# A change to a kernel

A Trainium2 kernel in raw Bass. Each change is traced through the code before it is run; then its result is given, and at the end why.

## The inputs

The reference program's inputs, by name, type and shape:

~~~text
L0_attn_x: float32 [8, 256, 256]
L0_attn_Wq: float32 [256, 2048]
L0_attn_bq: float32 [2048]
L0_attn_Wk: float32 [256, 512]
L0_attn_bk: float32 [512]
L0_attn_Wv: float32 [256, 512]
L0_attn_bv: float32 [512]
L0_attn_Wo: float32 [2048, 256]
L0_attn_bo: float32 [256]
L0_ffn_router_w: float32 [64, 256]
L0_ffn_w1: float32 [64, 96, 256]
L0_ffn_v1: float32 [64, 96, 256]
L0_ffn_w2: float32 [64, 96, 256]
~~~

## The kernel

This version passes the check below. Parts that the changes do not touch are left out, as marked.

~~~python
import concourse.bass as bass
from concourse import mybir
from contextlib import ExitStack, contextmanager
import numpy as np
B, S, D = 8, 256, 256
P = 128
T = B * S
TILES = T // P
KD = D // P
H, DH, KV = 16, 128, 4
G = H // KV
E, F, C = 64, 96, 32
EG = 4
GROUPS = E // EG
ROW = D + E
BLOCKS = 4
BT = T // BLOCKS
EPS = 1e-5
SCALE = 1.0 / float(np.sqrt(DH))
LOWEST = -3.0e38
ROOT_BITS = float(0x5f3759df)
STEPS = 16
WORK_PER_BLOCK = KV * (G + 1) + KD + STEPS + 4 + 2
CHUNK = 256
CHUNKS = T // CHUNK
PARTS = 4
PG = GROUPS // PARTS
SPLITS = KD + 2 + 2
class Tally:
    def __init__(self, sem):
        self.sem, self.fixed, self.turn = sem, 0, None
    def add(self, n=1):
        self.fixed += n
        return self.now()
    def now(self, back=0):
        value = self.fixed - back
        return value if self.turn is None else self.turn + value
@contextmanager
def turns(engine, count, rates):
    with engine.Fori(0, count) as i:
        before = [t.fixed for t, _ in rates]
        for t, per in rates:
            t.turn = i * per
        yield i
        for (t, per), was in zip(rates, before):
            assert t.fixed - was == per, (t.fixed - was, per)
    for t, per in rates:
        t.fixed += per * (count - 1)
        t.turn = None
def macaron_kernel(nc, x_in, wq_in, bq_in, wk_in, bk_in, wv_in, bv_in, wo_in, bo_in, router_in, up_in, down_in, out):
    f32, f32r, i32, u32 = mybir.dt.float32, mybir.dt.float32r, mybir.dt.int32, mybir.dt.uint32
    ALU, ACT, AX = mybir.AluOpType, mybir.ActivationFunctionType, mybir.AxisListType
    ds = bass.ds
    table = nc.dram_tensor("token_table", (T + 1, ROW), f32).ap()
    ctx = ExitStack()
    with ctx:
        def sem(name):
            return ctx.enter_context(nc.semaphore(name))
        def sb(stack, name, shape, dt=f32):
            return stack.enter_context(nc.sbuf_tensor(name, shape, dt))
        x = sb(ctx, "x", [P, TILES, D])
        ident = sb(ctx, "ident", [P, P])
        token_of_column = sb(ctx, "token_of_column", [P, CHUNK])
        token_i32 = sb(ctx, "token_i32", [P, CHUNK], i32)
        quadrant = sb(ctx, "quadrant", [P, EG])
        router_w = sb(ctx, "router_w", [P, KD, E])
        bq = sb(ctx, "bq", [P, H])
        bk = sb(ctx, "bk", [P, KV])
        bv = sb(ctx, "bv", [P, KV])
        bo = sb(ctx, "bo", [P, KD])
        warmed = sb(ctx, "warmed", [P, 1])
        stats = sb(ctx, "stats", [P, TILES, 6])
        ln = sb(ctx, "ln", [P, 6, TILES])
        mean, rstd = ln[:, 0, :], ln[:, 1, :]
        slot_token = sb(ctx, "slot_token", [P, GROUPS])
        slot_index = sb(ctx, "slot_index", [P, GROUPS], u32)
        slot_weight = sb(ctx, "slot_weight", [P, GROUPS])
        held_token = sb(ctx, "held_token", [P, GROUPS])
        last_token = sb(ctx, "last_token", [P, 2])
        limit = sb(ctx, "limit", [1, 1], i32)
        zero_row = sb(ctx, "zero_row", [1, ROW])
        UP, DOWN = EG * KD * 2 * F, EG * D
        def homes(stack, name, count):
            ups, downs = sb(stack, f"up_{name}", [P, count, UP]), sb(stack, f"down_{name}", [F, count, DOWN])
            return [(ups[:, n, :].rearrange("p (j k f) -> p j k f", j=EG, k=KD), downs[:, n, :].rearrange("f (j d) -> f j d", j=EG),
                     sem(f"loaded_{name}{n}")) for n in range(count)]
        with ExitStack() as lent:
            homes_q = homes(lent, "q", 4)
        wq = [sb(ctx, f"wq_{n}", [P, KD, H * DH], f32r) for n in ("hi", "lo")]
        wk = [sb(ctx, f"wk_{n}", [P, KD, KV * DH], f32r) for n in ("hi", "lo")]
        wv = [sb(ctx, f"wv_{n}", [P, KD, KV * DH], f32r) for n in ("hi", "lo")]
        with ExitStack() as lent:
            homes_o = homes(lent, "o", 3)
        wo = [sb(ctx, f"wo_{n}", [P, H, D], f32r) for n in ("hi", "lo")]
        moe = ExitStack()
        with moe:
            with ExitStack() as ring:
                homes_r = homes(ring, "r", 3)
            with ExitStack() as ring:
                onehot = sb(ring, "onehot", [P, PARTS, PG, CHUNK], f32r)
                sb(ring, "rest_of_homes", [P, 3 * (UP + DOWN) - GROUPS * CHUNK])
                router = ExitStack()
                with router:
                    xn = sb(router, "xn", [P, TILES, D])
                    xnT = sb(router, "xnT", [P, 2, 2, KD, P])
# ... lines 106 to 108 left out
                    struck = sb(router, "struck", [P, TILES, E])
                    chosen = sb(router, "chosen", [P, TILES // 2, 2, E])
                    expw = sb(router, "expw", [P, TILES, E])
                    wsum = sb(router, "wsum", [P, 2, TILES])
                    exp8 = sb(router, "exp8", [P, TILES, 8])
                    key_i32 = sb(router, "key_i32", [P, T // 2], i32)
                    key_of_column = sb(router, "key_of_column", [P, T // 2])
                    keys = sb(router, "keys", [P, T // 2])
                    best = sb(router, "best", [P, C])
                    merged = sb(router, "merged", [E, 2 * C])
                    slot_keys = sb(router, "slot_keys", [E, C])
                    pieces = [sb(router, f"piece{n}", [P, 2048]) for n in range(3)]
                experts = ExitStack()
                with experts:
                    slots = sb(experts, "slots", [P, 4, ROW])
                    slotsT = sb(experts, "slotsT", [P, 2, KD, P])
                    gate = sb(experts, "gate", [P, 2, F])
                    hidden = sb(experts, "hidden", [P, 2, F])
                    hiddenT = sb(experts, "hiddenT", [F, 2, P])
                    weight4 = sb(experts, "weight4", [P, 2, EG])
                    y_parts = sb(experts, "y_parts", [P, GROUPS, 2, D], f32r)
                    with ExitStack() as ring:
                        homes_e = homes(ring, "e", 3)
                    sumT = sb(experts, "sumT", [P, KD, T])
                    wo_piece = sb(experts, "wo_piece", [P, 2048])
                    sb(experts, "rest_of_homes_e", [P, 3 * (UP + DOWN) - KD * T - 2048])
        with ExitStack() as attention:
            xn4 = sb(attention, "xn4", [P, 4, D])
            xT = [sb(attention, f"xT_{n}", [P, KD, BT], f32r) for n in ("hi", "lo")]
            q = [sb(attention, f"q_{n}", [P, 2, G, BT], f32r) for n in ("hi", "lo")]
            k = [sb(attention, f"k_{n}", [P, 2, BT], f32r) for n in ("hi", "lo")]
            v = [sb(attention, f"v_{n}", [P, 4, KV * DH], f32r) for n in ("hi", "lo")]
            probs = sb(attention, "probs", [P, 2, 4, S])
            probsT = [sb(attention, f"probsT_{n}", [P, 2, 2, S], f32r) for n in ("hi", "lo")]
            o = [sb(attention, f"o_{n}", [P, 2, 2, S], f32r) for n in ("hi", "lo")]
            yT = sb(attention, "yT", [P, KD, BT])
            negmax = sb(attention, "negmax", [P, 2, 4])
            rowsum = sb(attention, "rowsum", [P, 2, 4])
            rowinv = sb(attention, "rowinv", [P, 2, 4])
        bank = [ctx.enter_context(nc.psum_tensor(f"bank{n}", [P, 512], f32)) for n in range(8)]
        sums_ps = [[bank[4], bank[6], bank[7], bank[3]], [bank[0], bank[1], bank[2], bank[5]]]
        scores_ps, probsT_ps, work_ps, out_ps = bank[0:2], bank[2:4], bank[4:6], bank[6:8]
        x_loaded = [sem(f"x_loaded{n}") for n in range(4)]
        small_loaded = sem("small_loaded")
        piece_loaded = [sem(f"piece_loaded{n}") for n in range(5)]
        weights_high = sem("weights_high")
        weights_split = sem("weights_split")
        bq_scaled = sem("bq_scaled")
        constants = sem("constants")
        key_raw = sem("key_raw")
        key_ready = sem("key_ready")
        setup_link = sem("setup_link")
        link = sem("dve_link")
        zero_stored = sem("zero_stored")
        xn_ready = sem("xn_ready")
# ... lines 164 to 170 left out
        shifted = sem("shifted")
        exps = sem("exps")
        chosen_ready = sem("chosen_ready")
        scaled_ready = sem("scaled_ready")
        shifted8 = sem("shifted8")
        winv_ready = sem("winv_ready")
        weights_ready = sem("weights_ready")
        chosenT_raw = sem("chosenT_raw")
        first_ready = sem("first_ready")
        slot_raw = sem("slot_raw")
        slot_ready = sem("slot_ready")
        table_written = sem("table_written")
        gathered = [sem(f"gathered{n}") for n in range(4)]
        slotsT_raw = sem("slotsT_raw")
        slotsT_ready = sem("slotsT_ready")
        up_done = sem("up_done")
        gate_ready = sem("gate_ready")
        hidden_ready = sem("hidden_ready")
        hiddenT_raw = sem("hiddenT_raw")
        hiddenT_ready = sem("hiddenT_ready")
        down_done = sem("down_done")
        weight_ready = sem("weight_ready")
        y_high = sem("y_high")
        down_free = sem("down_free")
        onehot_free = [sem(f"onehot_free{n}") for n in range(2)]
# ... lines 196 to 225 left out
        AHEAD = [len(homes_r + homes_o), len(homes_q + homes_r + homes_o)]
        last_of_e = [max(g for g in range(GROUPS) if layer_homes[layer][g] in homes_e) for layer in range(2)]
        def home(layer, g):
            return layer_homes[layer][g]
        def loads_before(layer, g):
            place = home(layer, g)[2]
            return sum(home(l, n)[2] is place for l in range(2) for n in range(GROUPS) if (l, n) <= (layer, g))
        def halves(t, n):
            return [w[:, n * H // 2:(n + 1) * H // 2, :] for w in t]
        splits = [(pieces[kd][:], wq_in[kd * P:kd * P + P, :], [(pieces[kd][:], *[w[:, kd, :] for w in wq])], SCALE) for kd in range(KD)]
        both = pieces[2][:].rearrange("p (w k n) -> p w k n", w=2, k=KD)
        splits.append((None, None, [(both[:, n], *[w[:] for w in t]) for n, t in enumerate((wk, wv))], 1.0))
        wide = wo_piece[:].rearrange("p (h d) -> p h d", d=D)
        for n in range(2):
            splits.append((wide, wo_in[n * T // 2:(n + 1) * T // 2, :].rearrange("(h p) d -> p h d", p=P),
                           [(wide, *halves(wo, n))], 1.0))
        def place(n):
            return n // 4 % KV, n % 4 // 2, n % 2
        first_fills = [("xT", 0, 0), ("xT", 1, 0), ("k", 0, 0), ("q", 0, 0), ("q", 1, 0), ("v", 0, 0),
                       ("v", 1, 0), ("q", 2, 0), ("q", 3, 0)]
        SCORES_AT = 6
        def fills(n, last):
            if last and n >= 12:
                return []
            kv = (n // 4 + 1) % KV
            r = n % 4
            more = [("k", 0, kv), ("q", 0, kv)] if r == 0 else [("q", r, kv)]
            if n == 11 and not last:
                more += [("xT", h, 0) for h in range(KD)]
            tile = {14: 0, 15: 1, 0: 2, 16: 2, 1: 3}.get(n)
            if tile is not None:
                more.append(("v", tile, 0))
            return more
        def each_chunk(engine, most, run):
            def two(pair):
                for n in range(2):
                    c = pair * 2 + n
                    with engine.If(most >= c * CHUNK):
                        run(c, bank[n])
            two(0)
            with engine.If(most >= 2 * CHUNK):
                with engine.Fori(1, CHUNKS // 2) as pair:
                    two(pair)
        block = ctx.enter_context(nc.Block())
        @block.sync
        def _(sp):
            for n in range(4):
                sp.dma_start(x[:, 4 * n:4 * n + 4, :],
                             x_in[512 * n:512 * n + 512, :].rearrange("(a p) d -> p a d", p=P)).then_inc(x_loaded[n], 16)
            for dst, src in ((router_w, router_in), (bq, bq_in), (bk, bk_in), (bv, bv_in), (bo, bo_in)):
                sp.dma_start(dst[:], src).then_inc(small_loaded, 16)
            for n in range(KD):
                sp.dma_start(splits[n][0], splits[n][1]).then_inc(piece_loaded[n], 16)
            for n, src in enumerate((wk_in, wv_in)):
                sp.dma_start(both[:, n], src.rearrange("(k p) n -> p k n", p=P)).then_inc(piece_loaded[2], 16)
            xn_seen, weights_seen, downs_seen = Tally(xn_ready), Tally(weights_ready), Tally(down_done)
            def load(layer, g):
                up_home, down_home, loaded = home(layer, g)
                sp.dma_start(up_home, up_in[g * P:g * P + P, :].rearrange("p (j k f) -> p j k f", j=EG, k=KD)).then_inc(loaded, 16)
                sp.dma_start(down_home, down_in[g * F:g * F + F, :].rearrange("f (j d) -> f j d", j=EG)).then_inc(loaded, 16)
            def expert_layer(layer):
                rows = table[0:T, :].rearrange("(h p b) e -> h p b e", h=2, p=P)
                for n in range(4):
                    sp.wait_ge(xn_ready, xn_seen.add(4))
                    for half in range(2):
                        sp.dma_start(rows[half, :, 2 * n:2 * n + 2, 0:D],
                                     xn[:, 4 * n + half:4 * n + half + 3:2, :]).then_inc(table_written, 16)
                sp.wait_ge(weights_ready, weights_seen.add())
                for half in range(2):
                    sp.dma_start(rows[half, :, :, D:ROW],
                                 expw[:, half:TILES:2, :]).then_inc(table_written, 16)
                sp.wait_ge(slot_ready, 2 * layer + 2)
                if layer == 0:
                    sp.wait_ge(weights_split, 4)
                sp.wait_ge(gathered[3], 16 * (GROUPS // 4 * layer + 1))
                groups, loads = ((5, 4), (2, 1))[layer]
                before = downs_seen.now()
                for g in range(AHEAD[layer], GROUPS):
                    earlier = [n for n in range(g) if home(layer, n) is home(layer, g)]
                    after = max([(g - AHEAD[layer]) * groups // loads] + [n + 1 for n in earlier])
                    if after:
                        sp.wait_ge(down_done, before + after)
                    if layer == 0 and g == GROUPS - 3:
                        assert earlier[-1] >= last_of_e[0]
                        sp.dma_start(splits[3][0], splits[3][1]).then_inc(piece_loaded[3], 16)
                    load(layer, g)
                downs_seen.add(GROUPS)
            for g in range(AHEAD[0]):
                load(0, g)
            expert_layer(0)
            sp.wait_ge(weights_split, 5)
            sp.dma_start(splits[4][0], splits[4][1]).then_inc(piece_loaded[4], 16)
            sp.wait_ge(work_ready, len(first_fills) + len(fills(0, False)) + 1 + (BLOCKS - 1) * (WORK_PER_BLOCK - 2)
                       + sum(len(fills(n, True)) + 1 for n in range(1, 11)) + len(fills(11, True)))
            for g in range(len(homes_q)):
                load(1, g)
            sp.wait_ge(attention_done, 1)
            for g in range(len(homes_q), AHEAD[1]):
                load(1, g)
            expert_layer(1)
            sp.wait_ge(limit_ready, 2)
            most = nc.sync.value_load(limit[0:1, 0:1], min_val=0, max_val=T)
            with nc.sync.If(most >= T // 2):
                sp.wait_ge(late_final[1], B // 2)
            result = out.rearrange("(b h p) d -> h p b d", h=2, p=P)
            sp.dma_start(result[1], x[:, 1:TILES:2, :]).then_inc(out_stored, 16)
            for m in range(B // 2):
                sp.wait_ge(x_final, B // 2 + m + 1)
                sp.dma_start(result[0, :, 2 * m:2 * m + 2, :], x[:, 4 * m:4 * m + 3:2, :]).then_inc(out_stored, 16)
            sp.wait_ge(out_stored, 16 * (1 + B // 2))
        @block.gpsimd
        def _(pool):
            nc.gpsimd.memset(ident[:], 0.0).then_inc(setup_link, 1)
            nc.gpsimd.iota(token_i32[:], pattern=[[1, CHUNK]], base=0, channel_multiplier=0).then_inc(setup_link, 1)
            nc.gpsimd.memset(zero_row[:], 0.0).then_inc(setup_link, 1)
            pool.wait_ge(setup_link, 3)
            nc.gpsimd.affine_select(out=ident[:], in_=ident[:], compare_op=ALU.not_equal, fill=1.0, base=0,
                                    pattern=[[-1, P]], channel_multiplier=1).then_inc(constants, 1)
            nc.gpsimd.tensor_copy(token_of_column[:], token_i32[:]).then_inc(constants, 1)
            pool.wait_ge(constants, 2)
            pool.dma_start(table[T:T + 1, :], zero_row[0:1, :]).then_inc(zero_stored, 16)
            raw, tops, exp_seen = Tally(key_raw), Tally(top8_ready), Tally(exps)
            scales = Tally(scaled_ready)
            masks, inv, slot_seen = Tally(chosen_ready), Tally(winv_ready), Tally(slot_ready)
            written = Tally(table_written)
            moved, weighed = Tally(slotsT_raw), Tally(weight_ready)
            def expert_layer(layer):
                for half in range(2):
                    nc.gpsimd.iota(key_i32[64 * half:64 * half + 64, :], pattern=[[-1, 4], [-1024, 2], [-8, P]],
                                    base=T - 4 * half, channel_multiplier=0).then_inc(key_raw, 1)
                    pool.wait_ge(key_raw, raw.add())
                nc.gpsimd.tensor_copy(key_of_column[:], key_i32[:]).then_inc(key_ready, 1)
                pool.wait_ge(top8_ready, tops.add(4))
                nc.gpsimd.tensor_tensor(expw[:], logits[:], top8[:, :, 0:1].to_broadcast([P, TILES, E]),
                                        ALU.subtract).then_inc(shifted, 1)
                pool.wait_ge(exps, exp_seen.add(2))
                pool.wait_ge(winv_ready, inv.add())
                nc.gpsimd.tensor_tensor(expw[:], expw[:], wsum[:, 1, :].unsqueeze(2).to_broadcast([P, TILES, E]),
                                        ALU.mult).then_inc(scaled_ready, 1)
                pool.wait_ge(chosen_ready, masks.add(4))
                pool.wait_ge(scaled_ready, scales.add())
                nc.gpsimd.tensor_tensor(
                    expw[:].rearrange("p (h i) e -> p h i e", h=2), expw[:].rearrange("p (h i) e -> p h i e", h=2),
                    chosen[:].rearrange("p i h e -> p h i e"), ALU.mult).then_inc(weights_ready, 1)
                pool.wait_ge(slot_ready, slot_seen.add(2))
                pool.wait_ge(table_written, written.add(160))
                pool.wait_ge(zero_stored, 16)
                for g in range(GROUPS):
                    if g >= 4:
                        pool.wait_ge(slotsT_raw, moved.add())
                        pool.wait_ge(weight_ready, weighed.add())
                    nc.gpsimd.indirect_dma_start(
                        out=slots[:, g % 4, :], out_offset=None, in_=table[:, :],
                        in_offset=bass.IndirectOffsetOnAxis(ap=slot_index[:, g:g + 1], axis=0),
                    ).then_inc(gathered[g % 4], 16)
                moved.add(4)
                weighed.add(4)
                pool.wait_ge(down_done, GROUPS * layer + last_of_e[layer] + 1)
                nc.gpsimd.memset(sumT[:], 0.0).then_inc(sumT_zeroed, 1)
            def split_low(n):
                for m, (whole, hi, lo) in enumerate(splits[n][2]):
                    pool.wait_ge(weights_high, sum(len(p[2]) for p in splits[:n]) + m + 1)
                    nc.gpsimd.tensor_tensor(lo, whole, hi.bitcast(f32), ALU.subtract).then_inc(weights_split, 1)
            expert_layer(0)
            for n in range(3, 5):
                split_low(n)
            pool.wait_ge(attention_done, 1)
            expert_layer(1)
        @block.scalar
        def _(act):
            xnT_seen, logits_seen, shift_seen = Tally(xnT_raw), Tally(logits_raw), Tally(shifted)
            logitsT_seen = Tally(logitsT_raw)
            sT_seen, up_seen, hT_seen, down_seen = Tally(slotsT_raw), Tally(up_done), Tally(hiddenT_raw), Tally(down_done)
            weight_seen = Tally(weight_ready)
            def slot_step(s, parity, nxt, cur, prev):
                if prev:
                    act.wait_ge(hiddenT_raw, hT_seen.add())
                    nc.scalar.copy(hiddenT[:, 1 - parity, :], bank[5 - parity][0:F, 0:P]).then_inc(hiddenT_ready, 1)
                if nxt:
                    act.wait_ge(slotsT_raw, sT_seen.add())
                    nc.scalar.copy(slotsT[:, 1 - parity, :, :].rearrange("p k t -> p (k t)"),
                                   bank[1 - parity][:, 0:KD * P]).then_inc(slotsT_ready, 1)
                if cur:
                    act.wait_ge(up_done, up_seen.add())
                    nc.scalar.activation(gate[:, parity, :], bank[2 + parity][:, 0:F], ACT.Silu).then_inc(gate_ready, 1)
                if prev:
                    act.wait_ge(weight_ready, weight_seen.add())
                    act.wait_ge(down_done, down_seen.add())
                    nc.scalar.activation(y_parts[:, ds(s - 1, 1), 0, :].rearrange("p a d -> p (a d)"), bank[7 - parity][:, 0:D],
                                         ACT.Identity, scale=slot_weight[:, ds(s - 1, 1)]).then_inc(y_high, 1)
            def warm(function):
                nc.scalar.activation(warmed[:], bo[:, 0:1], function)
            def expert_layer(layer):
                if layer == 0:
                    warm(ACT.Exp)
                def copies(i, parity, before=True):
                    for pair in range(2):
                        act.wait_ge(xnT_raw, xnT_seen.add())
                        nc.scalar.copy(xnT[:, pair].rearrange("p t k c -> p (t k c)"), bank[pair][:]).then_inc(xnT_ready, 1)
                    if before:
                        copy_logits(i - 1)
                    act.wait_ge(logitsT_raw, logitsT_seen.add())
                    nc.scalar.copy(logitsT[:], bank[3 + parity][0:E, :]).then_inc(logitsT_ready, 1)
                def copy_logits(i):
                    act.wait_ge(logits_raw, logits_seen.add())
                    nc.scalar.copy(logits[:, 4 * i:4 * i + 4, :].rearrange("p t e -> p (t e)"),
                                   bank[2][:, 0:4 * E]).then_inc(logits_ready, 1)
                for i in range(4):
                    copies(i, i % 2, i > 0)
                copy_logits(3)
                if layer == 0:
                    split_high(2)
                act.wait_ge(shifted8, layer + 1)
                nc.scalar.activation(exp8[:], exp8[:], ACT.Exp).then_inc(exps, 1)
                act.wait_ge(shifted, shift_seen.add())
                nc.scalar.activation(expw[:], expw[:], ACT.Exp).then_inc(exps, 1)
                warm(ACT.Silu)
                act.wait_ge(slotsT_raw, sT_seen.add())
                nc.scalar.copy(slotsT[:, 0, :, :].rearrange("p k t -> p (k t)"), bank[0][:, 0:KD * P]).then_inc(slotsT_ready, 1)
                slot_step(0, 0, True, True, False)
                with turns(nc.scalar, 3, [(hT_seen, 4), (sT_seen, 4), (up_seen, 4), (weight_seen, 4), (down_seen, 4)]) as i:
                    for u in range(4):
                        slot_step(i * 4 + 1 + u, (1 + u) % 2, True, True, True)
                for s in range(13, GROUPS + 1):
                    slot_step(s, s % 2, s < GROUPS - 1, s < GROUPS, True)
                if layer == 0:
                    split_high(3)
                act.wait_ge(limit_ready, layer + 1)
                act.wait_ge(sumT_zeroed, layer + 1)
                most = nc.scalar.value_load(limit[0:1, 0:1], min_val=0, max_val=T)
                def keep(c, sums):
                    act.wait_ge(onehot_free[layer], c * PARTS + 2 * PARTS)
                    nc.scalar.copy(sumT[:, :, c * CHUNK:c * CHUNK + CHUNK] if isinstance(c, int) else
                                   sumT[:, :, ds(c * CHUNK, CHUNK)],
                                   sums[:].rearrange("p (k t) -> p k t", k=KD)).then_inc(sum_free[layer], 1)
                each_chunk(nc.scalar, most, keep)
                nc.scalar.drain().then_inc(sumT_ready, 1)
            def split_high(n):
                act.wait_ge(piece_loaded[n], 16 * (2 if splits[n][0] is None else 1))
                for whole, hi, _ in splits[n][2]:
                    nc.scalar.activation(hi, whole, ACT.Copy, scale=splits[n][3]).then_inc(weights_high, 1)
# ... lines 467 to 472 left out
            uses = [0]
            def take_high(dst, bias=None):
                act.wait_ge(work_ready, work_seen.add())
                src = work_ps[uses[0] % 2]
                uses[0] += 1
                src = src[:] if dst.ndim == 2 else src[:].rearrange("p (h s) -> p h s", h=2)
                if bias is None:
                    nc.scalar.copy(dst, src).then_inc(work_high, 1)
                else:
                    nc.scalar.activation(dst, src, ACT.Identity, bias=bias).then_inc(work_high, 1)
            def take_fill(what, n, kv):
                if what == "k":
                    take_high(k[0][:, kv % 2, :], bk[:, kv:kv + 1])
                elif what == "q":
                    take_high(q[0][:, kv % 2, n, :], bq[:, G * kv + n:G * kv + n + 1])
                else:
                    take_high((xT if what == "xT" else v)[0][:, n, :])
            def exps_of(n, head):
                act.wait_ge(scores_ready, scores_seen.add())
                act.wait_ge(negmax_ready, max_seen.add())
                for qt in range(2):
                    t = 2 * head + qt
                    nc.scalar.activation(probs[:, n % 2, t, :], scores_ps[head][:, qt * S:qt * S + S], ACT.Exp,
                                         bias=negmax[:, n % 2, t:t + 1],
                                         accum_out=rowsum[:, n % 2, t:t + 1]).then_inc(exp_ready, 1)
            def output():
                act.wait_ge(y_raw, y_seen.add())
                for d in range(KD):
                    nc.scalar.activation(yT[:, d, :], out_ps[d][:], ACT.Identity, bias=bo[:, d:d + 1]).then_inc(yT_ready, 1)
# ... lines 502 to 538 left out
        def _(dve):
            linked = Tally(link)
            def tie(ins):
                ins.then_inc(link, 1)
                dve.wait_ge(link, linked.add())
            nc.vector.sem_inc(down_free, 2)
            tie(nc.vector.memset(quadrant[:], 0.0))
# ... lines 546 to 556 left out
            def spread(tiles):
                for a in tiles:
                    last = nc.vector.bn_stats(stats[:, a, :], x[:, a, :])
                return last
            def moment_steps(a, b):
                even, odd = stats[:, a:b, 1], stats[:, a:b, 4]
                mean_, rstd_, half_gap, gap2, var = (ln[:, n, a:b] for n in range(5))
                def after_last(op, *args):
                    dve.wait_ge(link, linked.now())
                    op(*args).then_inc(link, 1)
                    linked.add()
# ... lines 568 to 580 left out
            def moments(a, b):
                for step in moment_steps(a, b):
                    step()
                dve.wait_ge(link, linked.now())
            def normalise(a, b):
                for a in range(a, b):
                    nc.vector.tensor_scalar(xn[:, a, :], x[:, a, :], mean[:, a:a + 1], rstd[:, a:a + 1],
                                            ALU.subtract, ALU.mult).then_inc(xn_ready, 1)
            def slot_step(s, parity, u, cur, prev):
                if cur:
                    dve.wait_ge(gathered[u], arrived[u].add(16))
                    tie(nc.vector.tensor_tensor(weight4[:, parity, :], slots[:, u, ds(s + D, EG, step=GROUPS)],
                                                quadrant[:], ALU.mult))
                    nc.vector.tensor_reduce(slot_weight[:, ds(s, 1)], weight4[:, parity, :], AX.X, ALU.add).then_inc(weight_ready, 1)
                    dve.wait_ge(gate_ready, gates_seen.add())
                    nc.vector.tensor_tensor(hidden[:, parity, :], gate[:, parity, :], bank[2 + parity][:, F:2 * F],
                                            ALU.mult).then_inc(hidden_ready, 1)
                if prev:
                    dve.wait_ge(y_high, high_seen.add())
                    nc.vector.scalar_tensor_tensor(
                        y_parts[:, ds(s - 1, 1), 1, :].rearrange("p a d -> p (a d)"), bank[7 - parity][:, 0:D],
                        slot_weight[:, ds(s - 1, 1)],
                        y_parts[:, ds(s - 1, 1), 0, :].rearrange("p a d -> p (a d)").bitcast(f32),
                        ALU.mult, ALU.subtract).then_inc(down_free, 1)
            def expert_layer(layer):
                for n in range(4):
# ... lines 607 to 617 left out
                    nc.vector.tensor_scalar(chosen[:, n % 2 * 4:n % 2 * 4 + 4, n // 2, :], struck[:, 4 * n:4 * n + 4, :],
                                            0.99 * LOWEST, None, ALU.is_lt).then_inc(chosen_ready, 1)
                dve.wait_ge(key_ready, key_seen.add())
                for n in range(2):
# ... lines 622 to 625 left out
                for n in range(C // 8):
# ... lines 627 to 629 left out
                    if n == 0:
                        dve.wait_ge(exps, 2 * layer + 1)
                        tie(nc.vector.tensor_reduce(wsum[:, 0, :], exp8[:], AX.X, ALU.add))
                        tie(nc.vector.reciprocal(wsum[:, 1, :], wsum[:, 0, :]))
                        nc.vector.tensor_scalar(wsum[:, 1, :], wsum[:, 1, :], 0.5, None, ALU.mult).then_inc(winv_ready, 1)
                nc.vector.tensor_copy(merged[:, 0:C], best[0:E, :])
                tie(nc.vector.tensor_copy(merged[:, C:2 * C], best[E:P, :]))
# ... lines 637 to 642 left out
                dve.wait_ge(slot_raw, slot_seen.add())
                for dst in (slot_token, slot_index):
                    nc.vector.tensor_scalar(dst[:], bank[4][:, 0:GROUPS], -1.0, float(T), ALU.mult, ALU.add).then_inc(slot_ready, 1)
                dve.wait_ge(slot_ready, 2 * layer + 2)
                tie(nc.vector.scalar_tensor_tensor(held_token[:], slot_token[:], float(T), slot_token[:], ALU.is_lt, ALU.mult))
                nc.vector.tensor_reduce(last_token[:, 0:1], held_token[:], AX.X, ALU.max).then_inc(last_token_ready, 1)
                if layer == 0:
                    split_low(2)
                slot_step(0, 0, 0, True, False)
                dve.wait_ge(last_token_raw, layer + 1)
                tie(nc.vector.reduce_max(last_token[0:1, 1:2], bank[5][0:1, 0:P], AX.X))
                nc.vector.tensor_copy(limit[:], last_token[0:1, 1:2]).then_inc(limit_ready, 1)
                with turns(nc.vector, 3, [(linked, 4), (gates_seen, 4), (high_seen, 4)] + [(t, 16) for t in arrived]) as i:
                    for u in range(4):
                        slot_step(i * 4 + 1 + u, (1 + u) % 2, (1 + u) % 4, True, True)
                for s in range(13, GROUPS + 1):
                    slot_step(s, s % 2, s % 4, s < GROUPS, True)
                dve.wait_ge(limit_ready, layer + 1)
                most = nc.vector.value_load(limit[0:1, 0:1], min_val=0, max_val=T)
                def mark(c, _):
                    dve.wait_ge(sum_link[layer], c + 1)
                    for part in range(PARTS):
                        dve.wait_ge(onehot_free[layer], c * PARTS + part + 1)
                        nc.vector.tensor_tensor(
                            onehot[:, part, :, :], token_of_column[:].unsqueeze(1).to_broadcast([P, PG, CHUNK]),
                            slot_token[:, PG * part:PG * part + PG].unsqueeze(2).to_broadcast([P, PG, CHUNK]),
                            ALU.is_equal).then_inc(onehot_ready[layer], 1)
                    dve.wait_ge(onehot_ready[layer], c * PARTS + PARTS)
                    nc.vector.tensor_scalar(slot_token[:], slot_token[:], -float(CHUNK), None,
                                            ALU.add).then_inc(sum_link[layer], 1)
                each_chunk(nc.vector, most, mark)
                with nc.vector.If(most >= T // 2):
                    for m in range(B // 2):
                        dve.wait_ge(late_raw[layer], m + 1)
# ... lines 677 to 679 left out
            def add_sums(half, m):
                xa = x[:, 4 * m + half:4 * m + half + 3:2, :]
                return nc.vector.tensor_tensor(xa, xa, sums_ps[half][m][:].rearrange("p (a d) -> p a d", a=2), ALU.add)
            def add_early(m):
                dve.wait_ge(sums_raw, sums_seen.add())
                add_sums(0, m).then_inc(x_final, 1)
            def split_low(n):
                dve.wait_ge(weights_high, sum(len(p[2]) for p in splits[:n + 1]))
                for whole, hi, lo in splits[n][2]:
                    nc.vector.scalar_tensor_tensor(lo, whole, splits[n][3], hi.bitcast(f32), ALU.mult,
                                                   ALU.subtract).then_inc(weights_split, 1)
            def first_keys(n):
                return slot_keys[:, 8 * n:8 * n + 8]
# ... lines 693 to 712 left out
            dve.wait_ge(small_loaded, 80)
            nc.vector.tensor_scalar(bq[:], bq[:], SCALE, None, ALU.mult).then_inc(bq_scaled, 1)
            dve.wait_ge(bq_scaled, 1)
            high_work, pT_high = Tally(work_high), Tally(probsT_high)
            scores_seen, exp_seen, y_seen = Tally(scores_ready), Tally(exp_ready), Tally(y_ready)
            uses, taken = [0], Tally(work_taken)
            def normalise_tokens(i):
                for t in range(4):
                    a = i * 4 + t if isinstance(i, int) else i * 4 + (t + 4)
                    last = nc.vector.tensor_scalar(xn4[:, t, :], x[:, ds(a, 1), :].rearrange("p a d -> p (a d)"),
                                                   mean[:, ds(a, 1)], rstd[:, ds(a, 1)], ALU.subtract, ALU.mult)
                last.then_inc(xn4_ready, 1)
            def take_low(hi, lo, bias=None):
                dve.wait_ge(work_high, high_work.add())
                src = work_ps[uses[0] % 2]
                uses[0] += 1
                src = src[:] if hi.ndim == 2 else src[:].rearrange("p (h s) -> p h s", h=2)
                if bias is None:
                    nc.vector.tensor_tensor(lo, src, hi.bitcast(f32), ALU.subtract).then_inc(work_taken, 1)
                else:
                    nc.vector.scalar_tensor_tensor(lo, src, bias, hi.bitcast(f32), ALU.add, ALU.subtract).then_inc(work_taken, 1)
                taken.add()
            def take_fill(what, n, kv):
                if what == "k":
                    take_low(*[t[:, kv % 2, :] for t in k], bk[:, kv:kv + 1])
                elif what == "q":
                    take_low(*[t[:, kv % 2, n, :] for t in q], bq[:, G * kv + n:G * kv + n + 1])
                else:
                    take_low(*[t[:, n, :] for t in (xT if what == "xT" else v)])
            def maxima(n):
                for head in range(2):
                    dve.wait_ge(scores_ready, scores_seen.add())
                    nc.vector.reduce_max(negmax[:, n % 2, 2 * head:2 * head + 2],
                                         scores_ps[head][:].rearrange("p (t s) -> p t s", t=2), AX.X,
                                         negate=True).then_inc(negmax_ready, 1)
            def normalise_probs(n):
                dve.wait_ge(exp_ready, exp_seen.add(4))
                tie(nc.vector.reciprocal(rowinv[:, n % 2, :], rowsum[:, n % 2, :]))
                for t in range(4):
                    last = nc.vector.tensor_scalar(probs[:, n % 2, t, :], probs[:, n % 2, t, :],
                                                   rowinv[:, n % 2, t:t + 1], None, ALU.mult)
                last.then_inc(probs_ready, 1)
# ... lines 755 to 767 left out
            def chores(count):
                while between and count:
                    between.pop(0)()
                    count -= 1
            def step(n, i=None, last=False):
                kv, bb, hp = place(n)
                if not (last and n == 15):
# ... lines 775 to 807 left out
            while between:
                between.pop(0)()
            with turns(nc.vector, BLOCKS - 1, [(linked, 16), (high_work, WORK_PER_BLOCK - 2), (taken, WORK_PER_BLOCK), (pT_high, 32),
                                               (scores_seen, 32), (exp_seen, 64), (y_seen, 2)]) as i:
                for n in range(1, STEPS + 1):
                    step(n, i)
            for n in range(1, STEPS):
                step(n, last=True)
            moments(0, TILES - 4)
            last = output(BLOCKS - 1)
# ... lines 818 to 826 left out
        def _(pe):
            mm = nc.tensor.matmul
            xn_seen, xnT_seen, logits_taken = Tally(xn_ready), Tally(xnT_ready), Tally(logits_ready)
            chosen_seen, keys_seen = Tally(chosen_ready), Tally(first_ready)
            arrived = [Tally(s) for s in gathered]
            sT_seen, hidden_seen, hT_seen = Tally(slotsT_ready), Tally(hidden_ready), Tally(hiddenT_ready)
            free_seen, logitsT_seen = Tally(down_free), Tally(logitsT_ready)
            def transpose_slots(s, parity, u):
                pe.wait_ge(gathered[u], arrived[u].add(16))
                for kd in range(KD):
                    last = nc.tensor.transpose(bank[parity][:, kd * P:kd * P + P],
                                               slots[:, u, kd * P:kd * P + P], ident[:])
                last.then_inc(slotsT_raw, 1)
            def slot_step(layer, s, parity, nxt, cur, prev):
                if prev:
                    pe.wait_ge(hidden_ready, hidden_seen.add())
                    nc.tensor.transpose(bank[5 - parity][0:F, 0:P], hidden[:, 1 - parity, :], ident[:]).then_inc(hiddenT_raw, 1)
                if nxt:
                    transpose_slots(s + 1, 1 - parity, (s + 1) % 4)
                if cur:
                    pe.wait_ge(slotsT_ready, sT_seen.add())
                    up_home, _, loaded = home(layer, s)
                    pe.wait_ge(loaded, 32 * loads_before(layer, s))
                    for kd in range(KD):
                        for j in range(EG):
                            last = mm(bank[2 + parity][32 * j:32 * j + 32, 0:2 * F], slotsT[:, parity, kd, 32 * j:32 * j + 32],
                                      up_home[:, j, kd, :], start=kd == 0, stop=kd == KD - 1, tile_position=(0, 32 * j))
                    last.then_inc(up_done, 1)
                if prev:
                    pe.wait_ge(hiddenT_ready, hT_seen.add())
                    down_home = home(layer, s - 1)[1]
                    pe.wait_ge(down_free, free_seen.add())
                    for j in range(EG):
                        last = mm(bank[7 - parity][32 * j:32 * j + 32, 0:D], hiddenT[:, 1 - parity, 32 * j:32 * j + 32],
                                  down_home[:, j, :], start=True, stop=True, tile_position=(0, 32 * j))
                    last.then_inc(down_done, 1)
            def expert_layer(layer):
                def logits_of(n):
                    pe.wait_ge(logitsT_ready, logitsT_seen.add())
                    if logits_taken.now() > 0:
                        pe.wait_ge(logits_ready, logits_taken.now())
                    for t in range(4):
                        last = nc.tensor.transpose(bank[2][:, t * E:t * E + E], logitsT[:, t * P:t * P + P], ident[0:E, 0:E])
                    last.then_inc(logits_raw, 1)
                    logits_taken.add()
                def transpose_tokens(u):
                    pe.wait_ge(xn_ready, xn_seen.add(2))
                    for t in range(2):
                        for kd in range(KD):
                            c = (2 * t + kd) * P
                            last = nc.tensor.transpose(bank[u % 2][:, c:c + P], xn[:, 2 * u + t, kd * P:kd * P + P], ident[:])
                    last.then_inc(xnT_raw, 1)
# ... lines 879 to 913 left out
                def sum_chunk(c, sums):
                    pe.wait_ge(sum_free[layer], c + 1)
                    for part in range(PARTS):
                        pe.wait_ge(onehot_ready[layer], c * PARTS + part + 1)
                        for g in range(PG):
                            for low in range(2):
                                for kd in range(KD):
                                    last = mm(sums[:, kd * CHUNK:kd * CHUNK + CHUNK],
                                              y_parts[:, PG * part + g, low, kd * P:kd * P + P], onehot[:, part, g, :],
                                              start=part == g == low == kd == 0,
                                              stop=low == 1 and PG * part + g == GROUPS - 1, skip_group_check=True)
                        last.then_inc(onehot_free[layer], 1)
# ... lines 926 to 928 left out
                def back(half, signal):
                    for m in range(B // 2):
                        for n in range(2):
                            for kd in range(KD):
                                c = n * D + kd * P
                                last = nc.tensor.transpose(sums_ps[half][m][:, c:c + P], columns[:, kd, half, 2 * m + n, :], ident[:])
                        last.then_inc(signal, 1)
                with nc.tensor.If(most >= T // 2):
                    back(1, late_raw[layer])
                back(0, sums_raw)
            pe.wait_ge(constants, 2)
            pe.wait_ge(small_loaded, 80)
            expert_layer(0)
# ... lines 942 to 945 left out
            def work(*needed):
                back = min([1] + [uses[0] - last_use[what] for what in needed])
                if issued.turn is not None or issued.fixed > back:
                    pe.wait_ge(work_taken, issued.now(back=back))
                issued.add()
                uses[0] += 1
                return work_ps[(uses[0] - 1) % 2]
            def three(dst, w, m, start, stop, shared=False):
                mm(dst, w[0], m[0], start=start, stop=False, skip_group_check=shared)
                mm(dst, w[0], m[1], start=False, stop=False, skip_group_check=shared)
                return mm(dst, w[1], m[0], start=False, stop=stop, skip_group_check=shared)
            def on_chip(what):
                pe.wait_ge(work_taken, issued.now(back=uses[0] - last_use[what]))
# ... lines 959 to 985 left out
            def transpose_probs(n):
                pe.wait_ge(probs_ready, probs_seen.add())
                for head in range(2):
                    for qt in range(2):
                        for c in range(2):
                            last = nc.tensor.transpose(probsT_ps[head][:, c * S + qt * P:c * S + qt * P + P],
                                                       probs[:, n % 2, 2 * head + qt, c * P:c * P + P], ident[:])
                    last.then_inc(probsT_raw, 1)
            def output_product(n):
                kv, bb, hp = place(n)
                on_chip("o")
                for d in range(KD):
                    for head in range(2):
                        last = three(out_ps[d][:, bb * S:bb * S + S], [a[:, G * kv + 2 * hp + head, d * P:d * P + P] for a in wo],
                                     [a[:, n % 2, head, :] for a in o], n % STEPS == 0 and head == 0, n % STEPS == STEPS - 1 and head == 1,
                                     shared=True)
                if n % STEPS == STEPS - 1:
                    last.then_inc(y_raw, 1)
            def output():
                pe.wait_ge(yT_ready, yT_seen.add(KD))
                for pair in range(2):
                    ps = work()
                    for t in range(2):
                        for d in range(KD):
                            c = (2 * pair + t) * P
                            last = nc.tensor.transpose(ps[:, t * D + d * P:t * D + d * P + P], yT[:, d, c:c + P], ident[:])
                    last.then_inc(y_ready, 1)
# ... lines 1013 to 1055 left out
def kernel(L0_attn_x, L0_attn_Wq, L0_attn_bq, L0_attn_Wk, L0_attn_bk, L0_attn_Wv, L0_attn_bv, L0_attn_Wo, L0_attn_bo,
# ... lines 1057 to 1059 left out
    def arr(a):
        return np.ascontiguousarray(a)
# ... lines 1062 to 1074 left out
    args = [nc.dram_tensor(n, a.shape, mybir.dt.from_np(a.dtype), kind="ExternalInput").ap() for n, a in arrays.items()]
    result = nc.dram_tensor("out", (T, D), mybir.dt.float32, kind="ExternalOutput").ap()
# ... lines 1077 to 1080 left out
~~~

## The check

Each version is built for the chip and then run in the instruction-level simulator with its race detector on. The run must end, and the outputs must be finite and agree with the reference within bounds. A version can fail by a data race, a semaphore race, a deadlock, NaN or inf, wrong values, a read of memory that it has not written, or a refusal by the build. The simulator fills memory that was never written with NaN and refuses most reads of bytes that still belong to an earlier tile.

## Change 1, to the kernel above

~~~diff
--- before.py
+++ after.py
@@ -22,6 +22,7 @@
 STEPS = 16
 WORK_PER_BLOCK = KV * (G + 1) + KD + STEPS + 4 + 2
 CHUNK = 256
+RING = 8
 CHUNKS = T // CHUNK
 PARTS = 4
 PG = GROUPS // PARTS
@@ -61,7 +62,6 @@
         x = sb(ctx, "x", [P, TILES, D])
         ident = sb(ctx, "ident", [P, P])
         token_of_column = sb(ctx, "token_of_column", [P, CHUNK])
-        token_i32 = sb(ctx, "token_i32", [P, CHUNK], i32)
         quadrant = sb(ctx, "quadrant", [P, EG])
         router_w = sb(ctx, "router_w", [P, KD, E])
         bq = sb(ctx, "bq", [P, H])
@@ -79,6 +79,7 @@
         last_token = sb(ctx, "last_token", [P, 2])
         limit = sb(ctx, "limit", [1, 1], i32)
         zero_row = sb(ctx, "zero_row", [1, ROW])
+        negmax, rowsum, rowinv = (sb(ctx, name, [P, 2, 4]) for name in ("negmax", "rowsum", "rowinv"))
         UP, DOWN = EG * KD * 2 * F, EG * D
         def homes(stack, name, count):
             ups, downs = sb(stack, f"up_{name}", [P, count, UP]), sb(stack, f"down_{name}", [F, count, DOWN])
@@ -120,7 +121,7 @@
                     pieces = [sb(router, f"piece{n}", [P, 2048]) for n in range(3)]
                 experts = ExitStack()
                 with experts:
-                    slots = sb(experts, "slots", [P, 4, ROW])
+                    slots = sb(experts, "slots", [P, RING, ROW])
                     slotsT = sb(experts, "slotsT", [P, 2, KD, P])
                     gate = sb(experts, "gate", [P, 2, F])
                     hidden = sb(experts, "hidden", [P, 2, F])
@@ -142,9 +143,6 @@
             probsT = [sb(attention, f"probsT_{n}", [P, 2, 2, S], f32r) for n in ("hi", "lo")]
             o = [sb(attention, f"o_{n}", [P, 2, 2, S], f32r) for n in ("hi", "lo")]
             yT = sb(attention, "yT", [P, KD, BT])
-            negmax = sb(attention, "negmax", [P, 2, 4])
-            rowsum = sb(attention, "rowsum", [P, 2, 4])
-            rowinv = sb(attention, "rowinv", [P, 2, 4])
         bank = [ctx.enter_context(nc.psum_tensor(f"bank{n}", [P, 512], f32)) for n in range(8)]
         sums_ps = [[bank[4], bank[6], bank[7], bank[3]], [bank[0], bank[1], bank[2], bank[5]]]
         scores_ps, probsT_ps, work_ps, out_ps = bank[0:2], bank[2:4], bank[4:6], bank[6:8]
@@ -180,7 +178,7 @@
         slot_raw = sem("slot_raw")
         slot_ready = sem("slot_ready")
         table_written = sem("table_written")
-        gathered = [sem(f"gathered{n}") for n in range(4)]
+        gathered = [sem(f"gathered{n}") for n in range(RING)]
         slotsT_raw = sem("slotsT_raw")
         slotsT_ready = sem("slotsT_ready")
         up_done = sem("up_done")
@@ -297,7 +295,7 @@
                 sp.wait_ge(slot_ready, 2 * layer + 2)
                 if layer == 0:
                     sp.wait_ge(weights_split, 4)
-                sp.wait_ge(gathered[3], 16 * (GROUPS // 4 * layer + 1))
+                sp.wait_ge(gathered[3], 16 * (GROUPS // RING * layer + 1))
                 groups, loads = ((5, 4), (2, 1))[layer]
                 before = downs_seen.now()
                 for g in range(AHEAD[layer], GROUPS):
@@ -336,12 +334,12 @@
         @block.gpsimd
         def _(pool):
             nc.gpsimd.memset(ident[:], 0.0).then_inc(setup_link, 1)
-            nc.gpsimd.iota(token_i32[:], pattern=[[1, CHUNK]], base=0, channel_multiplier=0).then_inc(setup_link, 1)
+            nc.gpsimd.iota(key_i32[:, 0:CHUNK], pattern=[[1, CHUNK]], base=0, channel_multiplier=0).then_inc(setup_link, 1)
             nc.gpsimd.memset(zero_row[:], 0.0).then_inc(setup_link, 1)
             pool.wait_ge(setup_link, 3)
             nc.gpsimd.affine_select(out=ident[:], in_=ident[:], compare_op=ALU.not_equal, fill=1.0, base=0,
                                     pattern=[[-1, P]], channel_multiplier=1).then_inc(constants, 1)
-            nc.gpsimd.tensor_copy(token_of_column[:], token_i32[:]).then_inc(constants, 1)
+            nc.gpsimd.tensor_copy(token_of_column[:], key_i32[:, 0:CHUNK]).then_inc(constants, 1)
             pool.wait_ge(constants, 2)
             pool.dma_start(table[T:T + 1, :], zero_row[0:1, :]).then_inc(zero_stored, 16)
             raw, tops, exp_seen = Tally(key_raw), Tally(top8_ready), Tally(exps)
@@ -371,15 +369,15 @@
                 pool.wait_ge(table_written, written.add(160))
                 pool.wait_ge(zero_stored, 16)
                 for g in range(GROUPS):
-                    if g >= 4:
+                    if g >= RING:
                         pool.wait_ge(slotsT_raw, moved.add())
                         pool.wait_ge(weight_ready, weighed.add())
                     nc.gpsimd.indirect_dma_start(
-                        out=slots[:, g % 4, :], out_offset=None, in_=table[:, :],
+                        out=slots[:, g % RING, :], out_offset=None, in_=table[:, :],
                         in_offset=bass.IndirectOffsetOnAxis(ap=slot_index[:, g:g + 1], axis=0),
-                    ).then_inc(gathered[g % 4], 16)
-                moved.add(4)
-                weighed.add(4)
+                    ).then_inc(gathered[g % RING], 16)
+                moved.add(RING)
+                weighed.add(RING)
                 pool.wait_ge(down_done, GROUPS * layer + last_of_e[layer] + 1)
                 nc.gpsimd.memset(sumT[:], 0.0).then_inc(sumT_zeroed, 1)
             def split_low(n):
@@ -443,10 +441,7 @@
                 act.wait_ge(slotsT_raw, sT_seen.add())
                 nc.scalar.copy(slotsT[:, 0, :, :].rearrange("p k t -> p (k t)"), bank[0][:, 0:KD * P]).then_inc(slotsT_ready, 1)
                 slot_step(0, 0, True, True, False)
-                with turns(nc.scalar, 3, [(hT_seen, 4), (sT_seen, 4), (up_seen, 4), (weight_seen, 4), (down_seen, 4)]) as i:
-                    for u in range(4):
-                        slot_step(i * 4 + 1 + u, (1 + u) % 2, True, True, True)
-                for s in range(13, GROUPS + 1):
+                for s in range(1, GROUPS + 1):
                     slot_step(s, s % 2, s < GROUPS - 1, s < GROUPS, True)
                 if layer == 0:
                     split_high(3)
@@ -652,11 +647,8 @@
                 dve.wait_ge(last_token_raw, layer + 1)
                 tie(nc.vector.reduce_max(last_token[0:1, 1:2], bank[5][0:1, 0:P], AX.X))
                 nc.vector.tensor_copy(limit[:], last_token[0:1, 1:2]).then_inc(limit_ready, 1)
-                with turns(nc.vector, 3, [(linked, 4), (gates_seen, 4), (high_seen, 4)] + [(t, 16) for t in arrived]) as i:
-                    for u in range(4):
-                        slot_step(i * 4 + 1 + u, (1 + u) % 2, (1 + u) % 4, True, True)
-                for s in range(13, GROUPS + 1):
-                    slot_step(s, s % 2, s % 4, s < GROUPS, True)
+                for s in range(1, GROUPS + 1):
+                    slot_step(s, s % 2, s % RING, s < GROUPS, True)
                 dve.wait_ge(limit_ready, layer + 1)
                 most = nc.vector.value_load(limit[0:1, 0:1], min_val=0, max_val=T)
                 def mark(c, _):
@@ -842,7 +834,7 @@
                     pe.wait_ge(hidden_ready, hidden_seen.add())
                     nc.tensor.transpose(bank[5 - parity][0:F, 0:P], hidden[:, 1 - parity, :], ident[:]).then_inc(hiddenT_raw, 1)
                 if nxt:
-                    transpose_slots(s + 1, 1 - parity, (s + 1) % 4)
+                    transpose_slots(s + 1, 1 - parity, (s + 1) % RING)
                 if cur:
                     pe.wait_ge(slotsT_ready, sT_seen.add())
                     up_home, _, loaded = home(layer, s)
~~~

### Trace

1. The diff, in order.
- `RING = 8` is added.
- `token_i32` (256 words) is removed.
- `negmax`, `rowsum`, `rowinv` (8 words each) move from `attention` to `ctx`.
- `slots` grows from 4 to `RING` rows of `ROW` = 320 words.
- `gathered` grows from 4 to 8 semaphores.
- sync waits on `gathered[3]` with `GROUPS // RING`.
- The setup iota and copy use `key_i32[:, 0:CHUNK]`.
- The gather loop uses `g >= RING`, `g % RING`, `add(RING)`.
- The scalar and vector `turns` loops over slot steps become `range(1, GROUPS + 1)`.
- The tensor engine uses `(s + 1) % RING`.

2. Space, in words per partition. The `ctx` small tensors come to 5242: x 4096, ident 128, token_of_column 256, quadrant 4, router_w 128, biases 26, warmed 1, stats and ln 192, slot tensors 64, last_token and limit 3, zero_row 320, the moved three 24. Weights add 12288 and 8192, so `moe` and `attention` start at 25722. The ring takes 7680, so `router` and `experts` start at 33402. Experts: slots 2560, slotsT 512, gate and hidden 384, hiddenT 256, weight4 8, y_parts 8192, homes_e 7680, total 19592. The peak is 52994 words = 211976 bytes. The Trainium skill's SBUF page gives about 208 KiB, leaving about 800 bytes. With 32-byte padding of the small tensors about 152 more bytes go. The allocator's rounding is not printed, so a small risk stays. Router shows 17696 words plus the three left-out lines, and its base drops by 232 words, so it only becomes easier.

3. Does the setup iota hit live bytes in `key_i32`? Its place is past the ring of 7680 words, so the early `load(0, g)` into `homes_r` misses it; `homes_q` and `homes_o` lie below 25722; `pieces` are separate tensors of the same stack. `[P, 1024]` i32 holds columns 0:256. The copy follows `pool.wait_ge(setup_link, 3)`, which closes its read-after-write on the iota. The layer 0 iota rewrites the tensor after `pool.wait_ge(constants, 2)`, which covers the copy. Both operands are in SBUF.

4. Gather reuse. g = 0..7 are issued without a ring wait. g = 8 waits `slotsT_raw` >= 1 and `weight_ready` >= 1, so row 0 has been transposed and its weights reduced; the reduce follows `tie(...)`, so the vector read of `slots` has completed. g = 11 waits for 4 of each, covering row 3; g = 15 waits for 8, covering row 7. Then `moved.add(8)` brings the tally to 16. In layer 1, g = 8 waits for 17. Per layer 16 increments come, so the tally agrees.

5. Can two gathers feed one `gathered` semaphore at once? Gathers g and g + 8 share it, and g + 8 is issued only after both readers passed their waits for g. s = 0 waits 16, s = 8 waits 32, layer 1 s = 0 waits 48, s = 8 waits 64. No partial sums mix. Sync waits `gathered[3]` >= 16 in layer 0 and 16 * (2 + 1) = 48 in layer 1; two gathers per layer use that semaphore, so 48 is g = 3 of layer 1. It cannot hang, since g = 3 precedes any ring wait.

6. Do the new rows 4..7 overwrite router data too early? `slots` occupies 33402..35962, inside `xn` (33402..37498). `xn` is read by the table stores and by the transposes. `pool.wait_ge(table_written, written.add(160))` covers ten stores of 16. `pool.wait_ge(slot_ready, ...)` lies behind routing, which needed those transposes. Closed. In layer 1 the rows also lie over `q` low, and `attention_done` precedes `expert_layer(1)`.

7. Everything after `slots` shifts by 1280 words against the router. `y_parts` is 37122..45314, over xn's tail through part of `key_of_column`, all below `pieces`, taking the left-out tensors as 1664 words. Its first write waits `down_done`, which depends on a gather, hence on `slot_ready`, `weights_ready` and `table_written`. `homes_e` starts at 45314, over the key tensors and `pieces`. Its loads wait `slot_ready`, and in layer 0 `weights_split` >= 4, which is splits 0, 1 and both of 2. Closed.

8. Experts against attention. `wo_piece` is 49410..51458, and attention ends at 50298 with `yT` at 49274..50298. So of the attention tensors `splits[4]` overlaps only `yT`. Before, the piece was at 48362..50410 against `o` high 47458..48482, `o` low 48482..49506 and `yT` above, so the overlap shrinks to the latest-written tensor. `yT` is written after `y_raw`, at the end of products that read `wo`; the wait that ties those products to `weights_split` is in left-out lines. Had `negmax` stayed at 50298, the piece would cover it; in `ctx` nothing aliases it.

9. Does attention overwrite `y_parts` or `sumT` still being read? `probs` (43130..45178) now lies over `y_parts`. The scalar engine writes it after `scores_ready`, from matmuls issued behind `sum_chunk` and `back`. The TensorE page says matmuls complete in program order. `probsT` and `o` lie over `sumT`, and their writes also follow tensor work later than `back`. Closed.

10. Unrolled loops. Old scalar trips covered s = 1..12 with parity `(1 + u) % 2` = s % 2 and all flags true; the new loop gives the same at s = 1..12, then s = 13, 14, 15 (`nxt` false), 16 (`cur` false). The tallies previously advanced 4 * 3 = 12, and now advance by single steps. Vector: s = 8 uses u = 0, s = 12 uses u = 4, s = 15 uses u = 7; the tensor engine transposes group s + 1 from `(s + 1) % 8`, the same row. `gathered[u]` and row u match the gather's `g % 8`. `arrived` on the tensor engine is built from all of `gathered`; the vector definition is left out. With integer s, `ds(s - 1, 1)` is the form already used for 13..16.

11. Cyclic waits? The tensor engine needs gather s + 1 at step s; gather 8 needs only transpose 0 and weight 0, both ready at step 0. The deeper ring loosens the chain. `down_free`, `y_high` and bank parities are unchanged.

12. Weighing. No fault was found. The riskiest new access is the un-waited gather into rows 4..7 over `xn`, closed by `pool.wait_ge(table_written, written.add(160))` and the `slot_ready` wait. Next come the about 800 spare bytes and the left-out vector `arrived`. A pass is expected.

Verdict before the run: it passes the check (chance of passing: 89 in 100).

### Result

The version passed the check. It also gave the right result on a Trainium2 chip.

## Why change 1 passed

A near version failed with a data race:

~~~text
RaceCondition: Single-core race (core 0)
WRITE(xn) without proper synchronization with prior op READ(token_i32) which is Pool instruction #10, but this WRITE is only synchronized with Pool instructions through #4.
Prior Instruction I-217 :  PL TensorCopy out=[dt.float32@token_of_column_set:[[256, 128], [1, 256]]] in=[dt.int32@token_i32_set:[[256, 128], [1, 256]]]  update:S[constants]++1
[cut]
~~~

From that version to this one:

~~~diff
--- before.py
+++ after.py
@@ -80,4 +80,5 @@
         limit = sb(ctx, "limit", [1, 1], i32)
         zero_row = sb(ctx, "zero_row", [1, ROW])
+        negmax, rowsum, rowinv = (sb(ctx, name, [P, 2, 4]) for name in ("negmax", "rowsum", "rowinv"))
         UP, DOWN = EG * KD * 2 * F, EG * D
         def homes(stack, name, count):
@@ -119,6 +120,4 @@
                     slot_keys = sb(router, "slot_keys", [E, C])
                     pieces = [sb(router, f"piece{n}", [P, 2048]) for n in range(3)]
-                with ExitStack() as setup:
-                    token_i32 = sb(setup, "token_i32", [P, CHUNK], i32)
                 experts = ExitStack()
                 with experts:
@@ -145,7 +144,4 @@
             o = [sb(attention, f"o_{n}", [P, 2, 2, S], f32r) for n in ("hi", "lo")]
             yT = sb(attention, "yT", [P, KD, BT])
-            negmax = sb(attention, "negmax", [P, 2, 4])
-            rowsum = sb(attention, "rowsum", [P, 2, 4])
-            rowinv = sb(attention, "rowinv", [P, 2, 4])
         bank = [ctx.enter_context(nc.psum_tensor(f"bank{n}", [P, 512], f32)) for n in range(8)]
         sums_ps = [[bank[4], bank[6], bank[7], bank[3]], [bank[0], bank[1], bank[2], bank[5]]]
@@ -339,10 +335,10 @@
         def _(pool):
             nc.gpsimd.memset(ident[:], 0.0).then_inc(setup_link, 1)
-            nc.gpsimd.iota(token_i32[:], pattern=[[1, CHUNK]], base=0, channel_multiplier=0).then_inc(setup_link, 1)
+            nc.gpsimd.iota(key_i32[:, 0:CHUNK], pattern=[[1, CHUNK]], base=0, channel_multiplier=0).then_inc(setup_link, 1)
             nc.gpsimd.memset(zero_row[:], 0.0).then_inc(setup_link, 1)
             pool.wait_ge(setup_link, 3)
             nc.gpsimd.affine_select(out=ident[:], in_=ident[:], compare_op=ALU.not_equal, fill=1.0, base=0,
                                     pattern=[[-1, P]], channel_multiplier=1).then_inc(constants, 1)
-            nc.gpsimd.tensor_copy(token_of_column[:], token_i32[:]).then_inc(constants, 1)
+            nc.gpsimd.tensor_copy(token_of_column[:], key_i32[:, 0:CHUNK]).then_inc(constants, 1)
             pool.wait_ge(constants, 2)
             pool.dma_start(table[T:T + 1, :], zero_row[0:1, :]).then_inc(zero_stored, 16)
~~~

The place most easily broken is the bytes that hold the setup iota. The near version put `token_i32` in its own `setup` stack after `router` closed. It therefore started where `router` starts, on the first bytes of `xn`. Its message names that pair: WRITE(xn) against READ(token_i32) by the Pool TensorCopy. The copy is Pool instruction #10, while the write was synchronized only through #4.

Here the iota and the copy use `key_i32[:, 0:CHUNK]`. `key_i32` is allocated in the same stack as `xn`, so the two are disjoint and the vector engine's early `xn` writes need no order against the copy. The next writer under that name is Pool's own iota in `expert_layer(0)`, issued after `pool.wait_ge(constants, 2)`, which needs the copy's increment. The expert buffers that alias `key_i32` are written only after routing. That rule comes from the code and the message: SBUF names that alias need an order between two engines when one of them writes; here the vector engine's writes to `xn`, disjoint from `key_i32`, need none against the Pool copy.

The eight-row ring holds because `if g >= RING:` waits on both `slotsT_raw` and `weight_ready` before a row is reused. The first gathers over `xn` follow `pool.wait_ge(table_written, written.add(160))` and the `slot_ready` wait. The printed tensors end at word 52994, or 211976 bytes, below about 208 KiB. The version passed the check and was right on the chip.

The trace in hindsight. The forecast was right. Step 3 decided the part that the near version breaks: it put `key_i32` in the router stack and closed both the read after the iota and the later rewrite. Steps 4 to 6 close the ring, and their counts stand: waits of 1, 4 and 8 for g = 8, 11 and 15, then 17 in layer 1.

Step 9 leaves out that `k` (36986..39034) and `v` (39034..43130) also lie over `y_parts`, and that `probsT`, from 45178, covers its last 136 words; the same tensor-order argument closes them. Step 12 ranked the gathers over `xn` above the iota's home.

The result settles the about 800 spare bytes. It also answers the vector-side `arrived`, whose definition is left out. Steps 7 and 8 rested partly on left-out lines.

To carry over. When a setup scratch tensor is removed and its use moved into a borrowed buffer, find which tensors share the new bytes and whether the first write to each is ordered after the last setup read. With a buffer disjoint from the early-written `xn`, Pool's own `constants` wait orders its next iota there after the copy, and the expert buffers over it are written after routing.
